# A change to a kernel

A Trainium2 kernel in raw Bass. Each change is traced through the code before it is run; then its result is given, and at the end why.

## The inputs

From the reference program:

~~~python
kernel_name = 'mk_adj_preln_d2_adj_r2_1d5219'
_drawn_inputs = setup_inputs
def setup_inputs(seed: int=0):
    np.random.seed(seed)
    _w = jnp.asarray
    def _rec_inputs():
        import jax
        import jax.numpy as jnp
        _gk = jax.random.key(seed)
        x = -0.0002928 + 1 * jax.random.normal(jax.random.fold_in(_gk, 1), (2048, 256), jnp.float32)
        _a = jax.random.bernoulli(jax.random.fold_in(_gk, 2), 0.0078125, (2048, 2048))
        _a = jnp.logical_or(_a, jnp.swapaxes(_a, -1, -2))
        _a = jnp.logical_or(_a, jnp.eye(2048, dtype=bool))
        _af = _a.astype(jnp.float32)
        _af = _af * jax.random.uniform(jax.random.fold_in(_gk, 3), (2048, 2048), jnp.float32, 0.05, 1000000000.0)
        adj = _af
        return (x, adj)
    x, adj = _rec_inputs()
    def _L0_gnn_setup():
        import jax, jax.numpy as jnp
        import numpy as np
        N_HEADS = 4
        N_HIDDEN = 256
        SLOPE = 0.01
        NEG = -1000000000.0
        key = jax.random.key(seed)
        k1, k2, k3, k4 = jax.random.split(key, 4)
        N, F_IN = (4096, 256)
        h = jax.random.normal(k1, (N, F_IN), dtype=jnp.float32)
        W = jax.random.normal(k2, (F_IN, N_HIDDEN * N_HEADS), dtype=jnp.float32) * 0.05
        a = jax.random.normal(k3, (N_HEADS, 2 * N_HIDDEN, 1), dtype=jnp.float32) * 0.05
        adj_mat = jnp.where(jax.random.uniform(k4, (N, N)) < 0.01, 0.0, NEG).astype(jnp.float32)
        return {'h': h, 'adj_mat': adj_mat, 'W': W, 'a': a}
    _L0_gnn_all = _L0_gnn_setup()
    _L0_gnn_in = {k: v for k, v in _L0_gnn_all.items() if k in ('W', 'a')}
    del _L0_gnn_all
    def _L1_gnn_setup():
        import jax, jax.numpy as jnp
        import numpy as np
        N = 4096
        F_IN = 256
        F_OUT = 256
        DENSITY = 0.01
        key = jax.random.key(seed)
        k_x, k_adj, k_w, k_b = jax.random.split(key, 4)
        input_features = jax.random.normal(k_x, (N, F_IN), dtype=jnp.float32)
        adj = (jax.random.uniform(k_adj, (N, N)) < DENSITY).astype(jnp.float32)
        idx = jnp.arange(N)
        adj = adj.at[idx, idx].set(1.0)
        W = jax.random.normal(k_w, (F_IN, F_OUT), dtype=jnp.float32) / np.sqrt(F_IN)
        b = jax.random.normal(k_b, (F_OUT,), dtype=jnp.float32) * 0.01
        return {'input_features': input_features, 'adj': adj, 'W': W, 'b': b}
    _L1_gnn_all = _L1_gnn_setup()
    _L1_gnn_in = {k: v for k, v in _L1_gnn_all.items() if k in ('W', 'b')}
    del _L1_gnn_all
    return {'x': x, 'adj': adj, 'L0_gnn_W': _L0_gnn_in['W'], 'L0_gnn_a': _L0_gnn_in['a'], 'L1_gnn_W': _L1_gnn_in['W'], 'L1_gnn_b': _L1_gnn_in['b']}
def setup_inputs(seed=0):
    import zlib
    import numpy as np
    out = dict(_drawn_inputs(seed))
    spreads = {}
    factors = {'L1_gnn_b': 6.897}
    for name, (base, spread) in spreads.items():
        noise = np.random.default_rng([zlib.crc32(name.encode()), seed]).standard_normal(out[name].shape)
        drawn = base * np.exp(spread * noise) if base else spread * noise
        out[name] = jnp.asarray(drawn.astype(out[name].dtype))
    for name, factor in factors.items():
        out[name] = (out[name] * factor).astype(out[name].dtype)
    return out
~~~

## The kernel

This version passes the check below. Parts that the changes do not touch are left out, as marked.

~~~python
from contextlib import ExitStack
import concourse.bass as bass
from concourse import mybir
P = 128
N = 2048
F = 256
HEADS = 4
NB = N // P
FK = F // P
UNITS = NB * HEADS
CH = NB // 2
BUFS = 4
BANK = 512
SLOPE = 0.01
EPS = 1e-5
P_SCALE = 2.0 ** 15
H_SCALE = 2.0 ** 11
W_SCALE = 2.0 ** 15
HT_SCALE = 2.0 ** -19
OUT_SCALE = 1.0 / (HEADS * P_SCALE * H_SCALE * W_SCALE * HT_SCALE)
def gnn_kernel(nc, x, adj, w0, a0, w1, b1, out):
# ... lines 22 to 24 left out
    bf16 = mybir.dt.bfloat16
    u16 = mybir.dt.uint16
# ... lines 27 to 36 stand in the diff
        return t.rearrange("(c p t) f -> p c t f", p=P, t=2)
    ctx = ExitStack()
    with ctx:
        where = {"": (nc.sbuf_base + 31) // 32 * 32}
        def size(shape, dt):
            n = 1
            for s in shape[1:]:
# ... lines 44 to 51 left out
        def alias(name, shape, dt, over, skip=0):
            return nc.alloc_sbuf_tensor_at(name, shape, dt, offset=where[over] + skip)
        D = place("dst_rows", [P, HEADS, N], fp32)
        AT = place("mask_t", [P, NB, CH, P, 2], u8)
        H = place("h_w_split", [P, HEADS, NB, 2 * F], fp16)
# ... lines 57 to 60 left out
        TA = place("probs_hi_t", [P, 2, NB, P], fp16)
        TB = place("probs_lo_t", [P, 2, NB, P], fp16)
# ... lines 63 to 66 left out
        DP = place("dst_pieces", [P, BANK], bf16)
        ident = place("ident", [P, P], fp32)
        src = place("src_bias", [P, UNITS], fp32)
        SEL = place("pick_rows", [P, HEADS], bf16)
# ... lines 71 to 77 left out
        out_scale = column(1)
# ... lines 79 to 81 left out
        late1, late2 = column(1), column(1)
        w_scale = column(1)
        MRL = alias("mask_rows_last", [P, N], u8, "adj_rows", 3 * N)
        def mask_slot(b):
            return AT[:, bass.ds(b, 1), :, :, :].rearrange("p b c i t -> p (b c i t)")
        HT1 = alias("h1_t", [P, FK, P], fp32, "x1_norm")
# ... lines 88 to 103 stand in the diff
        o += 4 * NB
        RS = alias("x_rstd", [P, NB], fp32, "x1_norm", o)
        o += 4 * NB
        MB = alias("x_bias", [P, NB], fp32, "x1_norm", o)
        o += 4 * NB
        WM = alias("w_max", [P, 8], fp32, "x1_norm", o)
        o += 4 * 8
        ST = alias("x_stats", [P, NB, 6], fp32, "x1")
        HIN = alias("hidden_in", [P, CH, 2, F], fp32, "adj_rows")
        HO = alias("hidden_split", [P, NB, 2 * F], f32r, "dst_rows")
        X1R = alias("x1_in", [P, CH, 2, F], fp32, "h_w_split")
        MC = alias("mask_columns", [P, BUFS, NB, P], f32r, "probs_hi")
        OH = alias("out_half", [P, BUFS, F], fp32, "h_w_split", 4 * NB * F)
        OX = alias("out_half_x1", [P, BUFS, F], fp32, "h_w_split", 4 * NB * F + 4 * BUFS * F)
        OUT = alias("out_rows", [P, 2, F], fp32, "h_w_split", 4 * NB * F + 8 * BUFS * F)
        deg = alias("deg", [P, NB], fp32, "h_w_split", 4 * NB * F + 10 * BUFS * F)
        rdeg = alias("rdeg", [P, NB], fp32, "h_w_split", 4 * NB * F + 10 * BUFS * F + 4 * NB)
# ... lines 121 to 132 stand in the diff
        x_in = [sem(f"x_in{g}") for g in range(4)]
        w0_in, a0_in, w1_in, b1_in = sem("w0_in"), sem("a0_in"), sem("w1_in"), sem("b1_in")
        adj_in, xres_in = [sem("adj_in0"), sem("adj_in1")], sem("xres_in")
# ... lines 136 to 157 stand in the diff
        probs_ready = sem("probs_ready")
        rsum_ready, rinv_ready = sem("rsum_ready"), sem("rinv_ready")
# ... lines 160 to 174 left out
        deg_ready, rdeg_ready, out_ready = sem("deg_ready"), sem("rdeg_ready"), sem("out_ready")
# ... lines 176 to 178 left out
        GROUPS = 2 * NB
# ... lines 180 to 183 left out
        def block_loop(eng, body, first=4, last=2):
            for ib in range(first):
                body(ib, ib % 2)
            with eng.Fori(first // 2, (NB - last) // 2) as pair:
                for parity in range(2):
                    body(2 * pair + parity, parity)
            for ib in range(NB - last, NB):
                body(ib, ib % 2)
        def final(ib):
            return isinstance(ib, int) and ib == NB - 1
        def logits_of(h, parity):
            return E[:, h, :] if h < HEADS - 1 else ADJ[:, parity, :]
# ... lines 196 to 206 stand in the diff
            def passed(b):
                if not isinstance(b, int):
# ... lines 209 to 224 left out
            def load_adj(ib, parity):
                if isinstance(ib, int) and ib == 1:
                    sp.wait_ge(pieces_ready, 1)
# ... lines 228 to 245 left out
            def transpose_mask(b):
# ... lines 247 to 251 left out
                last = isinstance(b, int) and b == NB - 1
                rows = MRL[:, :] if last else mask_slot(b + 1)
                sp.dma_start_transpose(mask_slot(b).bitcast(u16).rearrange("p (c i) -> p c i", c=CH),
                                       rows.bitcast(u16)).then_inc(mask_in, 16)
# ... lines 256 to 259 left out
            def slot(ib, h, parity):
# ... lines 261 to 271 left out
                if h == 1 and not (isinstance(ib, int) and ib + 2 >= NB):
# ... lines 273 to 277 left out
                    sp.wait_ge(mask_in, 16 * NB)
                    load_hidden(0)
# ... lines 280 to 298 stand in the diff
            transpose_hi(1, 1)
            transpose_lo(1, 1)
# ... lines 301 to 314 left out
            def store(c, t):
                sp.wait_ge(out_ready, 2 * c + t + 1)
                passed(c)
                rows = paired(out)[:, bass.ds(c, 1), t, :].rearrange("p b f -> p (b f)")
                sp.dma_start(rows, OUT[:, t, :]).then_inc(out_stored[t], 16)
# ... lines 320 to 325 left out
        def _(pool):
            nc.gpsimd.memset(ident[:, :], 0.0).then_inc(zeroed, 1)
            nc.gpsimd.memset(power[:, :], -0.5).then_inc(power_ready, 1)
# ... lines 329 to 335 stand in the diff
                pool.wait_ge(x_var_ready, g + 1)
                nc.gpsimd.tensor_scalar(VE[:, c], MV[:, c, 1], EPS, None, ALU.add).then_inc(x_veps_ready, 1)
                pool.wait_ge(x_veps_ready, g + 1)
                nc.gpsimd.tensor_tensor(RS[:, c], VE[:, c], power[:, :], ALU.pow).then_inc(x_rstd_ready, 1)
            def rstd_of(b):
                pool.wait_ge(mv_ready, b + 1)
                pool.sem_inc(passed_pool, 1)
                nc.gpsimd.tensor_scalar(veps[:, :], mv[:, 1:2], EPS, None, ALU.add).then_inc(veps_ready, 1)
# ... lines 344 to 349 left out
            def half_x1(c, t, j):
# ... lines 351 to 357 left out
                nc.gpsimd.tensor_tensor(OX[:, j, :], OH[:, j, :], res, ALU.add).then_inc(half_x1_ready, 1)
# ... lines 359 to 364 left out
            for j in range(BUFS):
                if j == 2:
                    pool.wait_ge(x1_in[1], 16)
# ... lines 368 to 436 stand in the diff
                act.wait_ge(logits_ready, u + 1)
                if past(u, HEADS):
                    act.wait_ge(rinv_ready, u - HEADS + 1)
                nc.scalar.activation(rows, rows, ACT.Exp, scale=-1.0,
                                     bias=nmax[:, h:h + 1], accum_out=rsum[:, h:h + 1]).then_inc(probs_ready, 1)
# ... lines 442 to 447 left out
            def h1_relu(b):
                act.wait_ge(h1_transposed, b + 1)
                nc.scalar.activation(HT1[:, :, :], PH.rearrange("p (k c) -> p k c", k=FK),
                                     ACT.Relu).then_inc(h1_ready, 1)
# ... lines 452 to 467 left out
            def cast(c, t, j):
# ... lines 469 to 479 left out
                for half in range(2):
                    rows = AT[:, bass.ds(2 * c + half, 1), :, t::2, :].rearrange("p b c m s -> p (b c) s m")
                    last = nc.scalar.activation(
                        MC[:, j, :, half * P // 2:(half + 1) * P // 2].rearrange("p (c s) m -> p c s m", s=2),
                        rows, ACT.Copy)
                last.then_inc(cast_ready, 1)
            def hidden_high(n):
                lo, hi = PARTS[n]
# ... lines 488 to 519 stand in the diff
                    slot(ib, h, parity)
            block_loop(act, body)
# ... lines 522 to 527 left out
            def out_half(q, j):
# ... lines 529 to 534 left out
                nc.scalar.activation(OH[:, j, :], AC[j][:, F:2 * F], ACT.Copy,
                                     scale=rdeg[:, bass.ds(q, 1)]).then_inc(out_half_ready, 1)
# ... lines 537 to 542 left out
                    cast(2 * quad + 2 + j // 2, j % 2, j)
            for j in range(BUFS):
# ... lines 545 to 558 stand in the diff
                    for k in range(FK):
                        c = (b * FK + k) * P
# ... lines 561 to 602 stand in the diff
            def seed(u, h):
                pe.wait_ge(relu_ready, u + 1)
                for c in range(4):
                    rows = slice(32 * c, 32 * c + 3 * HEADS)
                    last = nc.tensor.matmul(R[:, BANK * c:BANK * (c + 1)],
                                            SEL[rows, h:h + 1].to_broadcast([3 * HEADS, P]), DP[rows, :],
                                            start=False, stop=True, skip_group_check=True)
                last.then_inc(seeded, 1)
            def multiply(u, k, ib, h, parity):
# ... lines 612 to 615 left out
                for b in range(NB):
                    if b == NB // 2 and has(u + 4):
                        seed(u + 4, h)
                    last = nc.tensor.matmul(ACC[parity][:, :], TA[:, e, b, :], H[:, h, b, :],
                                            start=(h == 0 and b == 0), stop=False)
                last.then_inc(hi_multiplied, 1)
            def multiply_low(k, h, parity):
                e = h % 2
                pe.wait_ge(lo_in[e], 16 * (k + 1))
                for b in range(NB):
                    last = nc.tensor.matmul(ACC[parity][:, F:2 * F], TB[:, e, b, :], H[:, h, b, 0:F],
                                            start=False, stop=(h == HEADS - 1 and b == NB - 1))
                last.then_inc(unit_multiplied, 1)
            def transpose_h1(b):
# ... lines 630 to 632 left out
                for k in range(FK):
                    last = nc.tensor.transpose(PH[:, k * P:(k + 1) * P], HN1[:, k * P:(k + 1) * P], ident[:, :])
                last.then_inc(h1_transposed, 1)
            def hidden(b):
# ... lines 637 to 639 left out
                for k in range(FK):
                    last = nc.tensor.matmul(PG, HT1[:, k, :], W1[:, k, :],
                                            start=(k == 0), stop=(k == FK - 1))
                last.then_inc(hid_summed, 1)
            def slot(ib, h, parity):
# ... lines 645 to 648 left out
                    hidden(ib - 2)
# ... lines 650 to 666 stand in the diff
                for h in range(HEADS):
                    slot(ib, h, parity)
            block_loop(pe, body)
            def aggregate(q, j, lo=0, hi=NB):
# ... lines 671 to 674 left out
                for b in range(lo, hi):
                    last = nc.tensor.matmul(AC[j], MC[:, j, b, :], HO[:, b, :],
                                            start=(b == 0), stop=(b == NB - 1))
                if hi == NB:
                    last.then_inc(out_summed, 1)
# ... lines 680 to 698 left out
        def _(vec):
            chain = [0]
            def link(ins):
                chain[0] += 1
                ins.then_inc(vec_step, 1)
                vec.wait_ge(vec_step, chain[0])
            def x_bias(g):
                c = slice(4 * g, 4 * g + 4)
# ... lines 707 to 712 stand in the diff
                if last:
                    vec.wait_ge(probs_lo_ready, UNITS - 4)
                if not isinstance(ib, int):
# ... lines 716 to 780 stand in the diff
                if h == 0:
# ... lines 782 to 789 left out
                nc.vector.tensor_tensor_reduce(out=logits_of(h, parity), in0=R[:, :], in1=ADJ[:, parity, :],
                                               scale=-1.0, scalar=3.0e38, op0=ALU.add, op1=ALU.min,
                                               accum_out=nmax[:, h:h + 1]).then_inc(logits_ready, 1)
            def low(v, k, h, parity):
# ... lines 794 to 796 left out
                nc.vector.scalar_tensor_tensor(PB[:, h % 2, :], logits_of(h, parity), rinv[:, h:h + 1],
                                               PA[:, h % 2, :], ALU.mult, ALU.subtract).then_inc(probs_lo_ready, 1)
            def row_inverse(u, h):
                vec.wait_ge(probs_ready, u + 1)
                if past(u, HEADS):
                    vec.wait_ge(probs_lo_ready, u - HEADS + 1)
                nc.vector.tensor_scalar(rsum[:, h:h + 1], rsum[:, h:h + 1], 1.0 / P_SCALE, None,
                                        ALU.mult).then_inc(rsum_ready, 1)
                vec.wait_ge(rsum_ready, u + 1)
                if not isinstance(u, int):
                    vec.sem_inc(passed_vec, 1)
                nc.vector.reciprocal(rinv[:, h:h + 1], rsum[:, h:h + 1]).then_inc(rinv_ready, 1)
            def x1_sum(b, parity):
                vec.wait_ge(xres_in, 16 * (b + 1))
                vec.wait_ge(unit_multiplied, 4 * b + 4)
                nc.vector.scalar_tensor_tensor(X1[:, :], ACC[parity][:, F:2 * F], out_scale[:, :], X1[:, :],
                                               ALU.mult, ALU.add).then_inc(x1_half_ready, 1)
# ... lines 814 to 816 left out
                nc.vector.scalar_tensor_tensor(X1[:, :], ACC[parity][:, 0:F], out_scale[:, :], X1[:, :],
                                               ALU.mult, ALU.add).then_inc(x1_ready, 1)
# ... lines 819 to 831 left out
            def hidden(b):
                vec.wait_ge(hid_summed, b + 1)
                nc.vector.tensor_tensor(HID[:, :], PG, B1[:, :], ALU.add).then_inc(hid_ready, 1)
# ... lines 835 to 859 left out
            def degree(q):
                if isinstance(q, int) and q == 0:
                    vec.wait_ge(mask_in, 16 * NB)
                    vec.wait_ge(unit_multiplied, UNITS - 2)
                c, t = (q // 2, q % 2) if isinstance(q, int) else q
# ... lines 865 to 871 stand in the diff
                nc.vector.reciprocal(rdeg[:, bass.ds(at, 1)], deg[:, bass.ds(at, 1)]).then_inc(rdeg_ready, 1)
            def hidden_low(n):
                lo, hi = PARTS[n]
                vec.wait_ge(hid_hi_ready, n + 1)
# ... lines 876 to 905 stand in the diff
                    slot(ib, h, parity)
# ... lines 907 to 914 left out
            def finish(c, t, j):
# ... lines 916 to 922 left out
                nc.vector.scalar_tensor_tensor(OUT[:, t, :], AC[j][:, 0:F], rdeg[:, bass.ds(q, 1)], OX[:, j, :],
                                               ALU.mult, ALU.add).then_inc(out_ready, 1)
# ... lines 925 to 949 left out
~~~

## The check

Each version is built for the chip and then run in the instruction-level simulator with its race detector on. The run must end, and the outputs must be finite and agree with the reference within bounds. A version can fail by a data race, a semaphore race, a deadlock, NaN or inf, wrong values, a read of memory that it has not written, or a refusal by the build. The simulator fills memory that was never written with NaN and refuses most reads of bytes that still belong to an earlier tile.

## Change 1, to the kernel above

~~~diff
--- before.py
+++ after.py
@@ -27,10 +27,10 @@
     u8 = mybir.dt.uint8
     ALU = mybir.AluOpType
     ACT = mybir.ActivationFunctionType
-    AX = mybir.AxisListType
+    AX0 = mybir.AxisListType
     x1_dram = nc.dram_tensor("x1_scratch", (N, F), fp32, kind="Internal").ap()
     hid_dram = nc.dram_tensor("hidden_scratch", (N, F), fp32, kind="Internal").ap()
-    dst_dram = nc.dram_tensor("dst_scratch", (3, HEADS, N), fp32, kind="Internal").ap()
+    dst_dram = nc.dram_tensor("dst_scratch", (HEADS, N), fp32, kind="Internal").ap()
     def blocks(t):
         return t.rearrange("(b p) f -> p b f", p=P)
     def paired(t):
@@ -88,16 +88,18 @@
         HID = alias("hidden", [P, F], fp32, "x1_norm")
         XA = alias("x_all", [P, NB, F], fp32, "logits")
         WR = alias("w0_raw", [P, FK, HEADS * F], fp32, "dst_rows", 4 * 2 * N)
-        AB = alias("a_rows", [P, HEADS, 2 * F], fp32, "dst_rows", 4 * 3 * N)
+        WT = alias("w0_t", [P, HEADS, FK, FK, P], fp32, "dst_rows", 4 * 3 * N)
+        WAX = alias("wa_spread", [P, FK, 4, P], fp32, "dst_rows", 4 * N)
         HT = alias("h_t", [P, FK, N], fp32, "probs_hi")
-        JUNK = alias("junk", [P, FK * 2 * HEADS, F], fp32, "probs_hi_t")
-        SD = alias("src_dst_rows", [2 * HEADS, N], fp32, "probs_hi_t")
+        SD = alias("src_dst_rows", [P, BANK], fp32, "probs_hi_t")
         DS = alias("dst_split", [P, BANK], fp32, "adj_rows", 4 * N)
         WS = alias("w0_split", [P, 2, FK, HEADS * F], fp16, "mask_t", 4 * N)
         HS = alias("h_split", [P, 2, FK, N], fp16, "mask_t", 8 * N)
         o = 0
-        WA = alias("wa", [P, FK, 2, HEADS], fp32, "x1_norm", o)
-        o += 4 * FK * 2 * HEADS
+        AX = alias("a_columns", [P, 4, HEADS, FK], fp32, "x1_norm", o)
+        o += 4 * 4 * HEADS * FK
+        AR = alias("a_rows", [2 * HEADS * FK, P], fp32, "x1_norm", o)
+        o += 4 * P
         MV = alias("x_mean_var", [P, NB, 2], fp32, "x1_norm", o)
         o += 4 * NB * 2
         VE = alias("x_var_eps", [P, NB], fp32, "x1_norm", o)
@@ -121,12 +123,15 @@
         def psum(name, cols):
             return ctx.enter_context(nc.psum_tensor(name, [P, cols], fp32))
         R = psum("ps_relu", N)
-        ACC = [psum(f"ps_acc{i}", BANK) for i in range(2)]
-        PHB, PGB = psum("ps_h", BANK), psum("ps_g", BANK)
+        Q = psum("ps_q", N)
+        PW = [Q[:, BANK * j:BANK * (j + 1)] for j in range(4)]
+        ACC, PHB, PGB = PW[0:2], PW[2], PW[3]
         PH, PG = PHB[:, 0:F], PGB[:, 0:F]
-        PP = [R[:, 0:2 * BANK], R[:, 2 * BANK:4 * BANK]]
-        PS = [ACC[0], ACC[1], PHB, PGB]
-        PW = [ACC[1], PHB, PGB]
+        PP = [Q[:, 0:2 * BANK], Q[:, 2 * BANK:4 * BANK]]
+        AXP = PGB[:, 0:2 * HEADS * FK].rearrange("p (h s c) -> p h s c", h=HEADS, s=2)
+        MAXT, MAXB = R[0:1, 0:P], R[:, BANK:BANK + 2]
+        WAP = R[:, 2 * BANK:2 * BANK + FK * 4 * HEADS].rearrange("p (k q h) -> p k q h", k=FK, q=4)
+        DSP, SRT = R[:, 2 * BANK:3 * BANK], R[:, 3 * BANK:4 * BANK]
         AC = [R[:, BANK * j:BANK * (j + 1)] for j in range(BUFS)]
         def sem(name):
             return ctx.enter_context(nc.semaphore(name))
@@ -136,22 +141,23 @@
         x1_stored, hid_stored = sem("x1_stored"), sem("hid_stored")
         hid_in = [sem(f"hid_in{n}") for n in range(4)]
         x1_in, out_stored = [sem("x1_in0"), sem("x1_in1")], [sem("out_stored0"), sem("out_stored1")]
-        dst_stored, dst_in = sem("dst_stored"), [None] + [sem(f"dst_in{h}") for h in range(1, HEADS)]
-        pieces_in = sem("pieces_in")
+        dst_stored, dst_in = sem("dst_stored"), [sem(f"dst_in{h}") for h in range(HEADS)]
         zeroed, ident_ready, power_ready = sem("zeroed"), sem("ident_ready"), sem("power_ready")
         vec_step = sem("vec_step")
         x_veps_ready = sem("x_veps_ready")
         x_var_ready, x_rstd_ready, x_bias_ready = sem("x_var_ready"), sem("x_rstd_ready"), sem("x_bias_ready")
-        h_ready, h_hi_ready, h_lo_ready = sem("h_ready"), sem("h_hi_ready"), sem("h_lo_ready")
+        h_ready = [sem(f"h_ready{g}") for g in range(4)]
+        h_hi_ready, h_lo_ready = sem("h_hi_ready"), sem("h_lo_ready")
         h_transposed, ht_ready = sem("h_transposed"), sem("ht_ready")
-        wa_ready = sem("wa_ready")
+        a_turned, a_ready, w_turned, wt_ready = sem("a_turned"), sem("a_ready"), sem("w_turned"), sem("wt_ready")
+        wa_summed, wa_zeroed, wa_ready = sem("wa_summed"), sem("wa_zeroed"), sem("wa_ready")
         w_max_ready, w_max_turned, w_max_found, w_max_spread = (
             sem("w_max_ready"), sem("w_max_turned"), sem("w_max_found"), sem("w_max_spread"))
         w_scale_ready, w_hi_ready, w_lo_ready = sem("w_scale_ready"), sem("w_hi_ready"), sem("w_lo_ready")
         sd_summed, sd_ready = sem("sd_summed"), sem("sd_ready")
-        dst0_spread, dst0_ready = sem("dst0_spread"), sem("dst0_ready")
+        dst0_spread = sem("dst0_spread")
         src_transposed, src_ready = sem("src_transposed"), sem("src_ready")
-        split_zeroed, pieces_ready = sem("split_zeroed"), sem("pieces_ready")
+        pieces_ready = sem("pieces_ready")
         hw_summed, hw_hi_ready, hw_lo_ready = sem("hw_summed"), sem("hw_hi_ready"), sem("hw_lo_ready")
         relu_ready, seeded = sem("relu_ready"), sem("seeded")
         logits_ready = sem("logits_ready")
@@ -196,11 +202,13 @@
         block = ctx.enter_context(nc.Block())
         @block.sync
         def _(sp):
-            for g in range(4):
+            def load_x(g):
                 sp.dma_start(XA[:, 4 * g:4 * g + 4, :], blocks(x)[:, 4 * g:4 * g + 4, :]).then_inc(x_in[g], 16)
+            load_x(0)
+            load_x(1)
             sp.dma_start(WR[:, :, :], w0.rearrange("(k p) d -> p k d", p=P)).then_inc(w0_in, 16)
-            sp.dma_start(AB[:, :, :].rearrange("p h d -> p (h d)"),
-                         a0.rearrange("h d o -> (h d o)").partition_broadcast(P)).then_inc(a0_in, 16)
+            load_x(2)
+            load_x(3)
             sp.dma_start(ADJ[:, 0, :], adj[0:P, :]).then_inc(adj_in[0], 16)
             sp.dma_start(W1[:, :, :], w1.rearrange("(k p) f -> p k f", p=P)).then_inc(w1_in, 16)
             sp.dma_start(B1[:, :], b1.partition_broadcast(P)).then_inc(b1_in, 16)
@@ -280,19 +288,19 @@
                 if final(ib) and h == 2:
                     sp.wait_ge(probs_lo_ready, UNITS)
                     load_hidden(1)
+            sp.wait_ge(sd_ready, 1)
+            for c in range(4):
+                sp.dma_start(dst_dram[:, BANK * c:BANK * (c + 1)], SD[32 * c:32 * c + HEADS, :])\
+                    .then_inc(dst_stored, 16)
+            sp.wait_ge(dst_stored, 64)
+            def load_dst(h):
+                sp.dma_start(D[:, h, :], dst_dram[h, :].partition_broadcast(P)).then_inc(dst_in[h], 16)
+            load_dst(1)
+            sp.wait_ge(w_lo_ready, 2)
+            load_dst(2)
+            load_dst(3)
+            load_dst(0)
             transpose_mask(0)
-            sp.wait_ge(sd_ready, 4)
-            for q in range(3):
-                sp.dma_start(dst_dram[q, :, :], SD[HEADS:2 * HEADS, :]).then_inc(dst_stored, 16)
-            sp.wait_ge(dst_stored, 48)
-            sp.wait_ge(split_zeroed, 1)
-            for c in range(4):
-                sp.dma_start(DS[32 * c:32 * c + 3 * HEADS, :],
-                             dst_dram.rearrange("q h n -> (q h) n")[:, BANK * c:BANK * (c + 1)])\
-                    .then_inc(pieces_in, 16)
-            sp.wait_ge(w_lo_ready, 1)
-            for h in range(1, HEADS):
-                sp.dma_start(D[:, h, :], dst_dram[0, h, :].partition_broadcast(P)).then_inc(dst_in[h], 16)
             load_adj(1, 1)
             transpose_hi(0, 0)
             transpose_lo(0, 0)
@@ -329,7 +337,7 @@
             pool.wait_ge(zeroed, 1)
             nc.gpsimd.affine_select(out=ident[:, :], in_=ident[:, :], compare_op=ALU.not_equal, fill=1.0,
                                     base=0, pattern=[[-1, P]], channel_multiplier=1).then_inc(ident_ready, 1)
-            nc.gpsimd.memset(DS[:, :], 0.0).then_inc(split_zeroed, 1)
+            nc.gpsimd.memset(WAX[:, :, :, :], 0.0).then_inc(wa_zeroed, 1)
             pool.wait_ge(power_ready, 1)
             for g in range(4):
                 c = slice(4 * g, 4 * g + 4)
@@ -368,69 +376,77 @@
                 half_x1(CH - 2 + j // 2, j % 2, j)
         @block.scalar
         def _(act):
+            nc.scalar.dma_start(AR[:, :], a0.rearrange("h d o -> (h d o)").rearrange("(r d) -> r d", d=P))\
+                .then_inc(a0_in, 16)
+            def a_columns():
+                act.wait_ge(a_turned, 1)
+                for q in range(4):
+                    last = nc.scalar.activation(AX[:, q, :, :], AXP[:, :, 0 if q == 3 else 1, :], ACT.Copy)
+                last.then_inc(a_ready, 1)
             def h_relu(g):
-                act.wait_ge(x_bias_ready, g + 1)
+                act.wait_ge(x_bias_ready, 1)
                 for b in range(4 * g, 4 * g + 4):
                     last = nc.scalar.activation(XA[:, b, :], XA[:, b, :], ACT.Relu, scale=RS[:, b:b + 1],
                                                 bias=MB[:, b:b + 1])
-                last.then_inc(h_ready, 1)
+                last.then_inc(h_ready[g], 1)
+            def w_columns(half):
+                act.wait_ge(w_turned, half + 1)
+                nc.scalar.activation(WT[:, 2 * half:2 * half + 2, :, :, :].rearrange("p h k d c -> p (h k d c)"),
+                                     R[:, 2 * BANK * half:2 * BANK * (half + 1)], ACT.Copy).then_inc(wt_ready, 1)
             def h_columns(g):
                 act.wait_ge(h_transposed, g + 1)
                 nc.scalar.activation(
                     HT[:, :, 4 * g * P:(4 * g + 4) * P].rearrange("p k (b c) -> p b k c", b=4),
                     PP[g % 2].rearrange("p (b k c) -> p b k c", b=4, k=FK),
-                    ACT.Copy).then_inc(ht_ready, 1)
+                    ACT.Relu).then_inc(ht_ready, 1)
             def h_high(g):
                 c = slice(4 * g * P, (4 * g + 4) * P)
                 act.wait_ge(ht_ready, g + 1)
                 nc.scalar.activation(HS[:, 0, :, c], HT[:, :, c], ACT.Copy, scale=H_SCALE).then_inc(h_hi_ready, 1)
-            h_relu(0)
+            def w_high(pair):
+                c = slice(2 * F * pair, 2 * F * (pair + 1))
+                act.wait_ge(w_scale_ready, 1)
+                nc.scalar.activation(WS[:, 0, :, c], WR[:, :, c], ACT.Copy, scale=w_scale[:, :]).then_inc(w_hi_ready, 1)
+            a_columns()
             h_relu(1)
+            w_columns(0)
+            w_columns(1)
             h_columns(0)
-            h_relu(2)
             h_columns(1)
-            h_relu(3)
+            w_high(0)
+            h_high(0)
             h_columns(2)
             h_columns(3)
-            def dst0_rows(g):
-                act.wait_ge(dst0_spread, g + 1)
-                nc.scalar.activation(D[:, 0, BANK * g:BANK * (g + 1)], R[:, BANK * g:BANK * (g + 1)], ACT.Copy)\
-                    .then_inc(dst0_ready, 1)
-            def w_high():
-                act.wait_ge(w_scale_ready, 1)
-                nc.scalar.activation(WS[:, 0, :, :], WR[:, :, :], ACT.Copy, scale=w_scale[:, :]).then_inc(w_hi_ready, 1)
-            h_high(0)
-            w_high()
-            for g in range(4):
-                act.wait_ge(sd_summed, g + 1)
-                nc.scalar.activation(SD[:, BANK * g:BANK * (g + 1)], PS[g][0:2 * HEADS, :], ACT.Copy, scale=SLOPE)\
-                    .then_inc(sd_ready, 1)
-                if g >= 1:
-                    h_high(g)
-            for g in range(4):
-                dst0_rows(g)
+            h_high(1)
+            act.wait_ge(sd_summed, 1)
+            nc.scalar.activation(SD[:, :], DSP, ACT.Copy).then_inc(sd_ready, 1)
+            h_high(2)
             act.wait_ge(src_transposed, 1)
             nc.scalar.activation(
-                src[:, :].rearrange("p (b h) -> p b h", h=HEADS),
-                ACC[0][:, 0:NB * 2 * HEADS].rearrange("p (b s h) -> p b s h", s=2, h=HEADS)[:, :, 0, :],
+                src[:, :].rearrange("p (c q h) -> p c q h", c=4, h=HEADS),
+                SRT.rearrange("p (q c r) -> p c q r", q=4, c=4)[:, :, :, 3 * HEADS:4 * HEADS],
                 ACT.Copy, scale=(1.0 - SLOPE) / SLOPE).then_inc(src_ready, 1)
+            h_high(3)
+            w_high(1)
             def hw_high(g):
                 pair, b = g // NB, g % NB
                 act.wait_ge(hw_summed, g + 1)
                 nc.scalar.activation(H[:, 2 * pair:2 * pair + 2, b, 0:F],
-                                     PW[g % 3][:, :].rearrange("p (h f) -> p h f", h=2),
+                                     PW[g % 4][:, :].rearrange("p (h f) -> p h f", h=2),
                                      ACT.Copy, scale=HT_SCALE).then_inc(hw_hi_ready, 1)
             def relu_term(u, h):
+                rows = D[:, h, :]
                 if isinstance(u, int) and u == 0:
                     act.wait_ge(src_ready, 1)
-                    act.wait_ge(dst0_ready, 4)
+                    act.wait_ge(dst0_spread, 1)
+                    rows = R[:, :]
                 else:
                     act.wait_ge(logits_ready, u)
-                if isinstance(u, int) and 1 <= u < HEADS:
-                    act.wait_ge(dst_in[u], 16)
+                if isinstance(u, int) and 1 <= u <= HEADS:
+                    act.wait_ge(dst_in[h], 16)
                 if not isinstance(u, int):
                     act.sem_inc(passed_act, 1)
-                nc.scalar.activation(R[:, :], D[:, h, :], ACT.Relu, scale=(1.0 - SLOPE) / SLOPE,
+                nc.scalar.activation(R[:, :], rows, ACT.Relu, scale=(1.0 - SLOPE) / SLOPE,
                                      bias=src[:, bass.ds(u, 1)]).then_inc(relu_ready, 1)
             def exp(u, h, parity):
                 rows = logits_of(h, parity)
@@ -488,32 +504,34 @@
                 act.wait_ge(hid_in[n], 16)
                 nc.scalar.activation(HO[:, 2 * lo:2 * hi, 0:F], HIN[:, lo:hi, :, :].rearrange("p c t f -> p (c t) f"),
                                      ACT.Copy).then_inc(hid_hi_ready, 1)
-            for g in range(4):
+            for g in range(3):
                 hw_high(g)
             relu_term(0, 0)
-            for g in range(4, 10):
+            for g in range(3, 8):
                 hw_high(g)
             relu_term(1, 1)
-            hw_high(10)
+            hw_high(8)
             exp(0, 0, 0)
-            for g in range(11, 14):
+            for g in range(9, 13):
                 hw_high(g)
             relu_term(2, 2)
+            hw_high(13)
+            exp(1, 1, 0)
             hw_high(14)
-            exp(1, 1, 0)
             high(0, 0, 0, 0)
             for g in range(15, 18):
                 hw_high(g)
             relu_term(3, 3)
             hw_high(18)
             exp(2, 2, 0)
+            hw_high(19)
             high(1, 0, 1, 0)
-            for g in range(19, 22):
+            for g in range(20, 23):
                 hw_high(g)
             relu_term(4, 0)
-            hw_high(22)
+            hw_high(23)
             exp(3, 3, 0)
-            for g in range(23, GROUPS):
+            for g in range(24, GROUPS):
                 hw_high(g)
             def body(ib, parity):
                 for h in range(HEADS):
@@ -545,14 +563,11 @@
                 out_half(NB - BUFS + j, j)
         @block.tensor
         def _(pe):
-            def keep_warm(n, moving, stationary):
+            def keep_warm(n):
                 for _ in range(n):
-                    nc.tensor.matmul(ACC[0][:, 0:moving.shape[-1]], stationary, moving, start=True, stop=True)
-            pe.wait_ge(ident_ready, 1)
-            pe.wait_ge(x_in[1], 16)
-            keep_warm(16, ident[:, :], ident[:, :])
-            for g in range(4):
-                pe.wait_ge(h_ready, g + 1)
+                    nc.tensor.matmul(SRT[:, 0:P], ident[:, :], ident[:, :], start=True, stop=True)
+            def turn_h(g):
+                pe.wait_ge(h_ready[g], 1)
                 if g >= 2:
                     pe.wait_ge(ht_ready, g - 1)
                 for b in range(4):
@@ -561,42 +576,80 @@
                         last = nc.tensor.transpose(PP[g % 2][:, c:c + P], XA[:, 4 * g + b, k * P:(k + 1) * P],
                                                    ident[:, :])
                 last.then_inc(h_transposed, 1)
-                if g < 3:
-                    keep_warm(6, ident[:, :], ident[:, :])
-            def spread_dst0(g):
-                pe.wait_ge(sd_ready, g + 1)
-                pick0 = ident[0:2 * HEADS, HEADS:HEADS + 1].to_broadcast([2 * HEADS, P])
-                nc.tensor.matmul(R[:, BANK * g:BANK * (g + 1)], pick0, SD[:, BANK * g:BANK * (g + 1)],
-                                 start=True, stop=True).then_inc(dst0_spread, 1)
+            def scores(c):
+                pe.wait_ge(ht_ready, c + 1)
+                for k in range(FK):
+                    last = nc.tensor.matmul(DSP, WAX[:, k, c, :], HT[:, k, BANK * c:BANK * (c + 1)],
+                                            start=(c == 0 and k == 0), stop=(c == 3 and k == FK - 1))
+                if c == 3:
+                    last.then_inc(sd_summed, 1)
+            pe.wait_ge(ident_ready, 1)
+            keep_warm(12)
+            pe.wait_ge(a0_in, 16)
+            nc.tensor.transpose(PGB[:, 0:2 * HEADS * FK], AR[:, :], ident[0:2 * HEADS * FK, 0:2 * HEADS * FK]).then_inc(a_turned, 1)
+            turn_h(0)
+            pe.wait_ge(w0_in, 16)
+            for half in range(2):
+                for h in range(2 * half, 2 * half + 2):
+                    for k in range(FK):
+                        for d in range(FK):
+                            c = h * BANK + (k * FK + d) * P
+                            f = h * F + d * P
+                            last = nc.tensor.transpose(R[:, c:c + P], WR[:, k, f:f + P], ident[:, :])
+                last.then_inc(w_turned, 1)
+            pe.wait_ge(a_ready, 1)
+            turn_h(1)
+            pe.wait_ge(wt_ready, 1)
             pe.wait_ge(w_max_ready, 1)
-            nc.tensor.transpose(PGB[0:1, 0:P], WM[:, 0:1], ident[:, :]).then_inc(w_max_turned, 1)
+            nc.tensor.transpose(MAXT, WM[:, 0:1], ident[:, :]).then_inc(w_max_turned, 1)
+            pe.wait_ge(wt_ready, 2)
+            for h in range(HEADS):
+                for k in range(FK):
+                    for d in range(FK):
+                        last = nc.tensor.matmul(WAP[:, k, :, h], WT[:, h, k, d, :], AX[:, :, h, d],
+                                                start=(d == 0), stop=(d == FK - 1))
+            last.then_inc(wa_summed, 1)
             pe.wait_ge(w_max_found, 1)
-            nc.tensor.matmul(PHB[:, 0:2], ident[0:1, 0:1].to_broadcast([1, P]), WM[0:1, 2:4],
+            nc.tensor.matmul(MAXB, ident[0:1, 0:1].to_broadcast([1, P]), WM[0:1, 2:4],
                              start=True, stop=True).then_inc(w_max_spread, 1)
+            keep_warm(6)
+            turn_h(2)
             pe.wait_ge(wa_ready, 1)
-            pe.wait_ge(w_scale_ready, 1)
-            for g in range(4):
-                pe.wait_ge(ht_ready, g + 1)
-                for k in range(FK):
-                    last = nc.tensor.matmul(PS[g][0:2 * HEADS, :], WA[:, k, :, :], HT[:, k, BANK * g:BANK * (g + 1)],
-                                            start=(k == 0), stop=(k == FK - 1))
-                last.then_inc(sd_summed, 1)
-                if g >= 1:
-                    spread_dst0(g - 1)
-            spread_dst0(3)
-            for b in range(NB):
-                last = nc.tensor.transpose(ACC[0][:, b * 2 * HEADS:(b + 1) * 2 * HEADS], SD[:, b * P:(b + 1) * P],
-                                           ident[0:2 * HEADS, 0:2 * HEADS])
-            last.then_inc(src_transposed, 1)
+            scores(0)
+            scores(1)
+            turn_h(3)
+            scores(2)
+            scores(3)
+            def src_columns():
+                pe.wait_ge(sd_ready, 1)
+                for q in range(4):
+                    last = nc.tensor.transpose(SRT[:, P * q:P * (q + 1)], SD[:, P * q:P * (q + 1)], ident[:, :])
+                last.then_inc(src_transposed, 1)
+            def spread_dst0():
+                pe.wait_ge(pieces_ready, 1)
+                pe.wait_ge(src_ready, 1)
+                for c in range(4):
+                    rows = slice(32 * c, 32 * c + 3 * HEADS)
+                    last = nc.tensor.matmul(R[:, BANK * c:BANK * (c + 1)],
+                                            SEL[rows, 0:1].to_broadcast([3 * HEADS, P]), DP[rows, :],
+                                            start=True, stop=True)
+                last.then_inc(dst0_spread, 1)
             def weigh(g):
                 pair, b = g // NB, g % NB
                 c = slice(2 * F * pair, 2 * F * (pair + 1))
-                if g >= 3:
-                    pe.wait_ge(hw_lo_ready, g - 2)
+                if g == 0:
+                    pe.wait_ge(ht_ready, 4)
+                if pair == 0 and b % 4 == 0:
+                    pe.wait_ge(h_hi_ready, b // 4 + 1)
+                    pe.wait_ge(h_lo_ready, b // 4 + 1)
+                if b == 0:
+                    pe.wait_ge(w_lo_ready, pair + 1)
+                if g >= 4:
+                    pe.wait_ge(hw_lo_ready, g - 3)
                 i = 0
                 for left, right in ((0, 0), (0, 1), (1, 0)):
                     for k in range(FK):
-                        last = nc.tensor.matmul(PW[g % 3][:, :], HS[:, left, k, b * P:(b + 1) * P], WS[:, right, k, c],
+                        last = nc.tensor.matmul(PW[g % 4][:, :], HS[:, left, k, b * P:(b + 1) * P], WS[:, right, k, c],
                                                 start=(i == 0), stop=(i == 5))
                         i += 1
                 last.then_inc(hw_summed, 1)
@@ -650,17 +703,14 @@
                 multiply_low(k, h, parity)
                 if h == 3 and past(ib, 1):
                     transpose_h1(ib - 1)
-            pe.wait_ge(w_lo_ready, 1)
-            pe.wait_ge(h_hi_ready, 4)
-            pe.wait_ge(h_lo_ready, 4)
-            pe.wait_ge(sd_ready, 4)
-            pe.wait_ge(src_ready, 1)
             for g in range(GROUPS):
                 weigh(g)
-                if g == 7:
-                    pe.wait_ge(pieces_ready, 1)
-                if 7 <= g <= 19 and g % 4 == 3:
-                    seed((g - 7) // 4, (g - 7) // 4 % 4)
+                if g == 0:
+                    src_columns()
+                if g == 2:
+                    spread_dst0()
+                if g % 5 == 0 and 1 <= g // 5 <= 4:
+                    seed(g // 5 - 1, g // 5 - 1)
             pe.wait_ge(hw_lo_ready, GROUPS)
             pe.wait_ge(w1_in, 16)
             def body(ib, parity):
@@ -707,6 +757,21 @@
                 vec.wait_ge(x_rstd_ready, g + 1)
                 nc.vector.scalar_tensor_tensor(MB[:, c], MV[:, c, 0], -1.0, RS[:, c], ALU.mult, ALU.mult)\
                     .then_inc(x_bias_ready, 1)
+            def x_stats(g):
+                vec.wait_ge(x_in[g], 16)
+                for b in range(4 * g, 4 * g + 4):
+                    last = nc.vector.bn_stats(ST[:, b, :], XA[:, b, :])
+                link(last)
+                for b in range(4 * g, 4 * g + 4):
+                    last = nc.vector.bn_aggr(MV[:, b, :], ST[:, b, :])
+                last.then_inc(x_var_ready, 1)
+            def x_norm(g):
+                vec.wait_ge(x_rstd_ready, g + 1)
+                vec.wait_ge(x_var_ready, g + 1)
+                for b in range(4 * g, 4 * g + 4):
+                    last = nc.vector.tensor_scalar(XA[:, b, :], XA[:, b, :], MV[:, b, 0:1], RS[:, b:b + 1],
+                                                   ALU.subtract, ALU.mult)
+                last.then_inc(h_ready[g], 1)
             def mask_rows(ib, parity):
                 vec.wait_ge(adj_in[parity], 8 * (ib - parity) + 16)
                 last = isinstance(ib, int) and ib == NB - 1
@@ -716,65 +781,65 @@
                     vec.sem_inc(passed_vec, 1)
                 rows = MRL[:, :] if last else mask_slot(ib + 1)
                 nc.vector.tensor_scalar(rows, ADJ[:, parity, :], 0.0, None, ALU.not_equal).then_inc(mask_rows_ready, 1)
-            for g in range(4):
-                vec.wait_ge(x_in[g], 16)
-                for b in range(4 * g, 4 * g + 4):
-                    last = nc.vector.bn_stats(ST[:, b, :], XA[:, b, :])
-                link(last)
-                for b in range(4 * g, 4 * g + 4):
-                    last = nc.vector.bn_aggr(MV[:, b, :], ST[:, b, :])
-                last.then_inc(x_var_ready, 1)
-                if g >= 1:
-                    x_bias(g - 1)
-            x_bias(3)
-            vec.wait_ge(w0_in, 16)
-            nc.vector.tensor_reduce(WM[:, 0:1], WR[:, :, :], AX.XY, ALU.max, apply_absolute_value=True)\
-                .then_inc(w_max_ready, 1)
-            vec.wait_ge(a0_in, 16)
-            for k in range(FK):
-                for s in range(2):
-                    for h in range(HEADS):
-                        last = nc.vector.tensor_tensor_reduce(
-                            out=JUNK[:, (k * 2 + s) * HEADS + h, :], in0=WR[:, k, h * F:(h + 1) * F],
-                            in1=AB[:, h, s * F:(s + 1) * F], scale=1.0,
-                            scalar=0.0, op0=ALU.mult, op1=ALU.add, accum_out=WA[:, k, s, h:h + 1])
-                if k == 0:
-                    vec.wait_ge(w_max_turned, 1)
-                    link(nc.vector.tensor_reduce(WM[0:1, 4:5], PGB[0:1, 0:P], AX.X, ALU.max))
-                    link(nc.vector.tensor_scalar(WM[0:1, 2:3], WM[0:1, 4:5], 1e-30, None, ALU.max))
-                    nc.vector.reciprocal(WM[0:1, 3:4], WM[0:1, 2:3]).then_inc(w_max_found, 1)
-            last.then_inc(wa_ready, 1)
-            vec.wait_ge(w_max_spread, 1)
-            nc.vector.tensor_scalar(out_scale[:, :], PHB[:, 0:1], OUT_SCALE, None, ALU.mult)
-            nc.vector.tensor_scalar(w_scale[:, :], PHB[:, 1:2], W_SCALE, None, ALU.mult).then_inc(w_scale_ready, 1)
-            mask_rows(0, 0)
             vec.wait_ge(ident_ready, 1)
             quarter = ident[:, :].rearrange("p (c r) -> p c r", c=4)
             sel = ident[:, :].rearrange("p (c h) -> p h c", h=HEADS)
-            link(nc.vector.tensor_reduce(WM[:, 4:8], sel, AX.X, ALU.add))
+            link(nc.vector.tensor_reduce(WM[:, 4:8], sel, AX0.X, ALU.add))
             nc.vector.tensor_scalar(SEL[:, :], WM[:, 4:8], 1.0, None, ALU.mult)
-            nc.vector.tensor_reduce(late1[:, :], quarter[:, :, HEADS:3 * HEADS], AX.XY, ALU.add, negate=True)
-            link(nc.vector.tensor_reduce(late2[:, :], quarter[:, :, 2 * HEADS:3 * HEADS], AX.XY, ALU.add, negate=True))
-            vec.wait_ge(w_hi_ready, 1)
-            nc.vector.scalar_tensor_tensor(WS[:, 1, :, :], WR[:, :, :], w_scale[:, :], WS[:, 0, :, :],
-                                           ALU.mult, ALU.subtract).then_inc(w_lo_ready, 1)
-            for g in range(4):
+            nc.vector.tensor_reduce(late1[:, :], quarter[:, :, HEADS:3 * HEADS], AX0.XY, ALU.add, negate=True)
+            link(nc.vector.tensor_reduce(late2[:, :], quarter[:, :, 2 * HEADS:3 * HEADS], AX0.XY, ALU.add, negate=True))
+            def w_low(pair):
+                c = slice(2 * F * pair, 2 * F * (pair + 1))
+                vec.wait_ge(w_hi_ready, pair + 1)
+                nc.vector.scalar_tensor_tensor(WS[:, 1, :, c], WR[:, :, c], w_scale[:, :], WS[:, 0, :, c],
+                                               ALU.mult, ALU.subtract).then_inc(w_lo_ready, 1)
+            def h_low(g):
                 c = slice(4 * g * P, (4 * g + 4) * P)
                 vec.wait_ge(h_hi_ready, g + 1)
                 nc.vector.scalar_tensor_tensor(HS[:, 1, :, c], HT[:, :, c], H_SCALE, HS[:, 0, :, c],
                                                ALU.mult, ALU.subtract).then_inc(h_lo_ready, 1)
+            def pieces():
+                vec.wait_ge(sd_ready, 1)
+                rest = SD[:, :]
+                for late in (late1, late2):
+                    link(nc.vector.tensor_scalar(DP[:, :], rest, 1.0, None, ALU.mult))
+                    link(nc.vector.scalar_tensor_tensor(DS[:, :], DP[:, :], late[:, :], rest, ALU.mult, ALU.add))
+                    rest = DS[:, :]
+                nc.vector.tensor_scalar(DP[:, :], rest, 1.0, None, ALU.mult).then_inc(pieces_ready, 1)
+            x_stats(0)
+            x_stats(1)
+            x_norm(0)
+            x_bias(1)
+            vec.wait_ge(w0_in, 16)
+            nc.vector.tensor_reduce(WM[:, 0:1], WR[:, :, :], AX0.XY, ALU.max, apply_absolute_value=True)\
+                .then_inc(w_max_ready, 1)
+            x_stats(2)
+            vec.wait_ge(w_max_turned, 1)
+            link(nc.vector.tensor_reduce(WM[0:1, 4:5], MAXT, AX0.X, ALU.max))
+            link(nc.vector.tensor_scalar(WM[0:1, 2:3], WM[0:1, 4:5], 1e-30, None, ALU.max))
+            nc.vector.reciprocal(WM[0:1, 3:4], WM[0:1, 2:3]).then_inc(w_max_found, 1)
+            x_stats(3)
+            x_norm(2)
+            vec.wait_ge(w_max_spread, 1)
+            nc.vector.tensor_scalar(out_scale[:, :], MAXB[:, 0:1], OUT_SCALE, None, ALU.mult)
+            nc.vector.tensor_scalar(w_scale[:, :], MAXB[:, 1:2], W_SCALE, None, ALU.mult).then_inc(w_scale_ready, 1)
+            vec.wait_ge(wa_zeroed, 1)
+            vec.wait_ge(wa_summed, 1)
+            for c in range(4):
+                last = nc.vector.tensor_scalar(WAX[:, :, c, 32 * c:32 * c + 4 * HEADS],
+                                               WAP.rearrange("p k q h -> p k (q h)"), SLOPE, None, ALU.mult)
+            last.then_inc(wa_ready, 1)
+            x_norm(3)
+            w_low(0)
+            h_low(0)
+            h_low(1)
+            pieces()
             vec.wait_ge(b1_in, 16)
-            def pieces():
-                vec.wait_ge(pieces_in, 64)
-                for late in (late1, late2):
-                    link(nc.vector.tensor_scalar(DP[:, :], DS[:, :], 1.0, None, ALU.mult))
-                    link(nc.vector.scalar_tensor_tensor(DS[:, :], DP[:, :], late[:, :], DS[:, :], ALU.mult, ALU.add))
-                nc.vector.tensor_scalar(DP[:, :], DS[:, :], 1.0, None, ALU.mult).then_inc(pieces_ready, 1)
             def hw_low(g):
                 pair, b = g // NB, g % NB
                 vec.wait_ge(hw_hi_ready, g + 1)
                 nc.vector.scalar_tensor_tensor(H[:, 2 * pair:2 * pair + 2, b, F:2 * F],
-                                               PW[g % 3][:, :].rearrange("p (h f) -> p h f", h=2), HT_SCALE,
+                                               PW[g % 4][:, :].rearrange("p (h f) -> p h f", h=2), HT_SCALE,
                                                H[:, 2 * pair:2 * pair + 2, b, 0:F],
                                                ALU.mult, ALU.subtract).then_inc(hw_lo_ready, 1)
             def logits(u, ib, h, parity):
@@ -865,7 +930,7 @@
                 at = 2 * c + t
                 nc.vector.tensor_reduce(deg[:, bass.ds(at, 1)],
                                         AT[:, :, bass.ds(c, 1), :, t].rearrange("p b c i -> p (b c) i"),
-                                        AX.XY, ALU.add).then_inc(deg_ready, 1)
+                                        AX0.XY, ALU.add).then_inc(deg_ready, 1)
                 vec.wait_ge(deg_ready, at + 1)
                 if not isinstance(at, int):
                     vec.sem_inc(passed_vec, 1)
@@ -876,30 +941,36 @@
                 nc.vector.tensor_tensor(HO[:, 2 * lo:2 * hi, F:2 * F],
                                         HIN[:, lo:hi, :, :].rearrange("p c t f -> p (c t) f"),
                                         HO[:, 2 * lo:2 * hi, 0:F], ALU.subtract).then_inc(hid_lo_ready, 1)
-            for g in range(4):
-                hw_low(g)
-            pieces()
-            for g in range(4, 8):
-                hw_low(g)
+            hw_low(0)
+            h_low(2)
+            hw_low(1)
+            h_low(3)
+            hw_low(2)
+            w_low(1)
+            hw_low(3)
+            mask_rows(0, 0)
+            hw_low(4)
             logits(0, 0, 0, 0)
-            for g in range(8, 12):
+            for g in range(5, 10):
                 hw_low(g)
             logits(1, 0, 1, 0)
-            hw_low(12)
+            hw_low(10)
             row_inverse(0, 0)
-            for g in range(13, 16):
+            for g in range(11, 15):
                 hw_low(g)
             logits(2, 0, 2, 0)
+            hw_low(15)
+            row_inverse(1, 1)
             hw_low(16)
             low(0, 0, 0, 0)
-            row_inverse(1, 1)
             for g in range(17, 20):
                 hw_low(g)
             logits(3, 0, 3, 0)
             hw_low(20)
+            row_inverse(2, 2)
+            hw_low(21)
             low(1, 0, 1, 0)
-            row_inverse(2, 2)
-            for g in range(21, GROUPS):
+            for g in range(22, GROUPS):
                 hw_low(g)
             def body(ib, parity):
                 for h in range(HEADS):
~~~

### Trace

1. Hunks in order.
 - `AX` becomes `AX0`; `dst_dram` shrinks to (HEADS, N).
 - Aliases: `WT` and `WAX` added over `dst_rows`, `AX` and `AR` over `x1_norm`, `SD` is now [P, 512]; `AB`, `JUNK`, `WA` go.
 - PSUM: `R` plus one tensor `Q`; PW has four banks, PP lies in Q, and MAXT/MAXB/DSP/SRT lie in R.
 - Semaphores: `h_ready` becomes a list, `dst_in[0]` is added, `pieces_in`, `dst0_ready` and `split_zeroed` go.
 - sync: load order, dst store and reload, `transpose_mask(0)` later.
 - gpsimd: memset of `WAX` instead of `DS`.
 - scalar: `a_columns`, `w_columns`, halves of `w_high`, new interleave.
 - tensor: turned weights, `scores`, `src_columns`, `spread_dst0`, `weigh` over four banks, seeds at g = 5, 10, 15, 20.
 - vector: `x_norm`, `w_low`, `h_low`, `pieces`, new interleave.

2. Space. `x1_norm`: AX 128 B, AR 512, MV 128, VE 64, RS 64, MB 64, WM 32, together 992 B. `HID` [P, F] fp32 needs 1024 B at the same base, so the set stays inside that span. In `dst_rows` (32768 B): WAX 8192–12288 in D row 1, WR 16384–24576 in row 2, WT 24576–32768 in row 3. They are disjoint. PSUM: R has 4 banks and Q has 4, which is all 8.

3. Does a reload of D destroy live data? `load_dst(1)` follows `dst_stored` 64, hence `sd_ready` and `sd_summed`; every read of WAX is over. `load_dst(2)` follows `w_lo_ready` 2; `w_low(1)` waits for `w_hi_ready` 2, so vector and scalar have finished with WR, and its transposes precede `w_turned`. `load_dst(3)` overwrites WT, whose last readers raise `wa_summed`, which vector consumed before `w_low`. Row 0 held nothing. All four are ordered.

4. The `a` path. AR rows are (h, s, c), 16 of them; the transpose gives [128, 16] in PGB, and `AXP` splits it 4, 2, 2. Slots q = 0..2 take s = 1 (dst), q = 3 takes s = 0 (src). PGB is Q bank 3, and `turn_h(1)` writes Q banks 2 and 3. Can it overwrite AXP under the scalar read? `pe.wait_ge(a_ready, 1)` stands before `turn_h(1)`; `turn_h(0)` uses banks 0 and 1 only.

5. R reuse in setup. Half 0 of the turned weights fills R banks 0–1, half 1 banks 2–3. MAXT (bank 0) waits for `wt_ready` 1; WAP (bank 2), MAXB (bank 1) and `keep_warm(6)` (bank 3) come after `wt_ready` 2. Vector reads bank 0 while PE writes 2, then banks 1 and 2 while PE writes 3 and Q. DSP reuses bank 2 only after `wa_ready`, which follows vector's WAP read. No two engines meet in a bank.

6. Accumulation. In WAP each (h, k) group runs d = 0 then d = 1 back to back, so a later start clears bits only over finished groups; the PSUM page of the Trainium skill says the data stays. DSP starts at c = 0, k = 0 and ends at c = 3, k = 1. `turn_h(3)` lands between `scores(1)` and `scores(2)`, but in Q, another bank, so the open sum keeps its bits.

7. Values. WAX is zero outside columns 32c..32c+15, so DSP row 32c+r holds chunk c of score r, and every other row is zero, not NaN. The memset is awaited by `wa_zeroed`. SRT slice q, row 32c+12+h, node p is block 4c+q, and `src` is laid out (c q h): unit (4c+q)·4+h. It matches. dst rows 32c..32c+3 go to `dst_dram` columns 512c on. The relu dropped from `x_norm` returns in `h_columns`; group 1 gets it twice, harmlessly.

8. `pieces`. late1 is −1 on rows 4–11 of a quadrant, late2 on 8–11. Rows 0–3 keep the high part, 4–7 the second, 8–11 the third. `link` separates every dependent pair; the second pass is in place element by element. DS needs no memset now, being fully written from SD. It lies on `ADJ[:, 1]`, and `load_adj(1, 1)` waits for `pieces_ready`.

9. Are the bits set for the seeds after the old spread went? `spread_dst0` writes 512 columns of each R bank over 128 partitions with `start=True`; a scalar write does not change bits, so `seed` with `start=False` adds. Each row tile uses its own bank. The spread waits for `src_ready` (bank 3 read) and `pieces_ready`; bank 2's read ended at `sd_ready`, and bank 0 and 1 reads precede `pieces` on vector. `relu_term(0)` reads and writes R within one instruction, after `dst0_spread`.

10. Missing dst wait? `relu_term(4, 0)` is the first read of `D[:, 0, :]`; `1 <= u <= HEADS` with `dst_in[h]` covers u = 4, and u = 1..3 wait for rows 1..3.

11. Normalisation counts. `x_bias(1)` is called once, and `h_relu` waits for `x_bias_ready` 1. `h_ready[0]`, `[2]`, `[3]` come from vector and `[1]` from scalar, one increment each. `x_norm` waits for its own `x_var_ready` as well as the pool's `x_rstd_ready`, so MV and RS are complete. A left-out wait on a larger `x_bias_ready` cannot be checked.

12. Deadlock before the loop. Vector stops at `w_max_turned`; PE reaches it after `turn_h(1)` and `wt_ready` 1, which need only groups 0 and 1. `turn_h(3)` needs `x_norm(3)`, behind `wa_ready`, which PE already passed. `h_low(1)` needs `h_high(1)`, after `h_columns(3)`, satisfied by that `turn_h(3)`. `weigh(0)` needs `ht_ready` 4, `h_lo_ready` 1, `w_lo_ready` 1: met. Scalar blocks at `src_transposed`, raised right after `weigh(0)`.

13. The weigh trips. g = 0..3 fill Q banks 0–3, free at `ht_ready` 4. g = 4 needs `hw_lo_ready` 1 and `h_lo_ready` 2. Vector's `w_low(1)` needs `w_high(1)`, which precedes `hw_high(0)`. g = 5 raises seed 0 (relu 1 exists); `logits(0)` follows `hw_low(4)`. g = 10 needs `hw_lo_ready` 7 and relu 2; `logits(1)` follows `hw_low(9)`, whose `hw_high(9)` comes after `exp(0)`, already runnable. g = 15 needs 12, g = 16 needs `w_lo_ready` 2.

14. Could the tight end stall? At g = 20, `hw_lo_ready` 17 and relu 4 are needed: `relu_term(3)` follows `logits(2)`, after `hw_low(14)`. `hw_low(19)` needs `hw_high(19)`, placed after `exp(2)`, which needs only `logits(2)`. `relu_term(4)` needs `logits(3)`; `hw_high(20..22)` before it need `hw_lo_ready` up to 19, supplied first. `row_inverse(2)` needs `exp(2)`. g = 31 needs 28, with no cycle. The handover state (relu 4, exp 3, high 1, low 1, inverse 2) equals the old one.

15. Mask overlap. WS begins 8192 B into `mask_t`; `mask_rows(0, 0)` writes slot 1 (2048–4096) and its transpose slot 0, so moving both past live WS and HS costs nothing. HT over `probs_hi` is last read by `h_low(3)`, before `logits(0)`, on which `high(0)` depends.

16. Forecast: no fault in the printed lines. The riskiest new access is `relu_term(0)` reading R where SRT, DSP and the seeds also live; `pe.wait_ge(src_ready, 1)` before the spread and the scalar wait on `dst0_spread` close it. A pass is expected; the remaining doubt lies in left-out lines.

Verdict before the run: it passes the check (chance of passing: 85 in 100).

### Result

The version passed the check. It also gave the right result on a Trainium2 chip.

## Why change 1 passed

A near version failed with a data race:

~~~text
PsumBankConflict: PSUM bank conflict (core 0): Activation READ(ps_relu) and the earlier DVE READ(ps_relu) both use PSUM bank 2, partitions 0-31, and nothing orders them: the earlier instruction is DVE instruction #63 and engine Activation is only synchronized with DVE instructions through #59.
[cut]
~~~

From that version to this one:

~~~diff
--- before.py
+++ after.py
@@ -800,6 +800,6 @@
                                                ALU.mult, ALU.subtract).then_inc(h_lo_ready, 1)
             def pieces():
-                vec.wait_ge(sd_summed, 1)
-                rest = DSP
+                vec.wait_ge(sd_ready, 1)
+                rest = SD[:, :]
                 for late in (late1, late2):
                     link(nc.vector.tensor_scalar(DP[:, :], rest, 1.0, None, ALU.mult))
~~~

The easiest place to break is R bank 2 at the end of `scores`. `DSP` is `R[:, 2 * BANK:3 * BANK]`, and two engines want the scores at once: scalar copies them out with `nc.scalar.activation(SD[:, :], DSP, ACT.Copy)`, and vector's `pieces` splits them.

In the near version `pieces` waited only for `sd_summed` and set `rest = DSP`. Scalar waits for the same semaphore, so both read bank 2 after it and nothing orders them. The message reports an Activation READ and an earlier DVE READ of `ps_relu` in bank 2. It names no source lines, but counting vector's printed compute instructions from 1 makes #59 the last of `x_norm(3)` and #63 the first of `pieces`, which in the near version reads `DSP`. The Activation read that can meet it is the copy to `SD`, and the differing lines fit this pair.

The passing version has `vec.wait_ge(sd_ready, 1)` and `rest = SD[:, :]`. The increment sits on the copy itself, so vector starts after scalar has finished and reads SBUF. Vector's read of the scores in bank 2 is gone; its earlier read of `WAP` there is ordered by `wa_ready`.

The rule is the message's, and the PSUM page of the Trainium skill agrees: reads against reads collide in one bank and quadrant, and on a chip colliding reads return mostly wrong data. The near version is shown only in the simulator; no chip run of it is given.

`spread_dst0` then overwrites bank 2 only after `pieces_ready`, which follows `sd_ready`.

The trace in hindsight. The forecast was right. Step 9 came nearest to the deciding fact: "bank 2's read ended at `sd_ready`" covers PE's later overwrite. Step 8 traced `pieces` from SD, but neither step asked whether scalar and vector could both read bank 2, nor quoted `vec.wait_ge(sd_ready, 1)`. Step 16 named `relu_term(0)` as the riskiest access, not this one. Step 5 checked bank meetings only before `scores`. Recounted and right: 992 B below 1024 B in step 2, `hw_lo_ready` 17 at g = 20 and 28 at g = 31 in step 14, mask slot 1 at 2048–4096 in step 15. Step 11 left a wait in unprinted lines open; the passing run settles that it does not hang.

To carry over. When a change lets two engines consume one matmul result, check whether both read the same PSUM bank and quadrant after the same semaphore: two reads collide too, unless something orders them, as when one engine waits for the other, or one reads an SBUF copy.
